# A change to a kernel

A Trainium2 kernel in raw Bass. Each change is traced through the code before it is run; then its result is given, and at the end why.

## The inputs

The reference program's inputs, by name, type and shape:

~~~text
L0_attn_x: float32 [4, 256, 256]
L0_attn_q_kernel: float32 [16, 256, 128]
L0_attn_kv_kernel: float32 [2, 8, 256, 128]
L0_attn_out_kernel: float32 [16, 128, 256]
L0_attn_q_norm_scale: float32 [128]
L0_attn_k_norm_scale: float32 [128]
L0_ffn_w_gate: float32 [256, 1024]
L0_ffn_w_up: float32 [256, 1024]
L0_ffn_w_down: float32 [1024, 256]
L1_attn_W_K: float32 [16, 128, 256]
L1_attn_W_Q: float32 [16, 128, 256]
L1_attn_W_V: float32 [16, 128, 256]
L1_attn_W_O: float32 [256, 2048]
L1_ffn_W1: float32 [1024, 256]
L1_ffn_W2: float32 [256, 1024]
L1_ffn_W3: float32 [1024, 256]
~~~

## The kernel

This version passes the check below. Parts that the changes do not touch are left out, as marked.

~~~python
from contextlib import ExitStack
import concourse.bass as bass
from concourse import mybir
F32 = mybir.dt.float32
F32R = mybir.dt.float32r
U8, U16 = mybir.dt.uint8, mybir.dt.uint16
ALU = mybir.AluOpType
ACT = mybir.ActivationFunctionType
AX_X = mybir.AxisListType.X
P = 128
D = 256
NC = D // P
TOK = 1024
TILES = TOK // P
DH = 128
PAIRS = 8
UNITS = 8 * PAIRS
HID = 1024
LN_EPS = 1e-5
RMS_EPS = 1e-6
ATTN_SCALE = 0.08838834764831845
ROPE_BASE = 10000.0
HIGH = 3.0e38
MASKED = -1.0e30
WA = (1024, 1536)
WA_FFN = 2048
WB = 512
WB_FFN = 1024
FIRST_SLOT, LOOP_FROM, LOOP_STEP, LOOPS, LAST_SLOT = -5, 11, 16, 3, 70
FIRST_TAIL = UNITS - 8 + 7
TAIL_SLOT = UNITS - 4
SECOND_OUTPUT_FROM, SECOND_OUTPUT_TQ = UNITS - 10, UNITS - 6
HI_HI, HI_LO, LO_HI = (0, 0), (0, 1), (1, 0)
PASSES = (HI_HI, HI_LO, LO_HI)
def live(it, c):
    return it is not None or 0 <= c < UNITS
def need(eng, sem, it, c, per=1):
    if it is not None:
        eng.wait_ge(sem, it * (LOOP_STEP * per) + max(c, 1))
    elif c > 0:
        eng.wait_ge(sem, c)
def need_pairs(eng, sem, it, c, per_pair):
    if it is not None:
        eng.wait_ge(sem, it * (2 * per_pair) + c)
    elif c > 0:
        eng.wait_ge(sem, c)
def build(nc, x_in, wa, wax, wb, wdown0, w2t, consts, scales, out):
    with ExitStack() as ctx:
        def sb(name, shape, dt=F32):
            return ctx.enter_context(nc.sbuf_tensor(name, shape, dt))
        def sem(name):
            return ctx.enter_context(nc.semaphore(name))
        bank = [ctx.enter_context(nc.psum_tensor(f"bank{i}", [P, 512], F32)) for i in range(8)]
        S_BANK, PJ_BANK, TQ_BANK, PT_BANK, O_BANK, OP_BANK = 0, 2, 4, 5, 6, 7
        x = sb("x", [P, TILES, D])
        xT = [sb("xT_hi", [P, NC, TOK], F32R), sb("xT_lo", [P, NC, TOK], F32R)]
        xn = sb("xn", [P, 4, D])
        raw_a = sb("raw_a", [P, 2, 1536])
        raw_b = sb("raw_b", [P, 2, WB_FFN])
        a_w = [[sb(f"a_{part}{s}", [P, WA_FFN], F32R) for part in ("hi", "lo")] for s in range(2)]
        b_w = [[sb(f"b_{part}{s}", [P, WB_FFN], F32R) for part in ("hi", "lo")] for s in range(2)]
        qk = sb("qk", [P, 4, TOK])
        v = sb("v", [P, 2, TILES, 2 * DH])
        enc = [sb("enc_hi", [P, 2, TOK], F32R), sb("enc_lo", [P, 2, TOK], F32R)]
        scores = sb("scores", [P, 2, 384])
        probs = sb("probs", [P, 4, 384])
        probs_t = sb("probs_t", [P, 2, 384])
        negmax = sb("negmax", [P, 2, 2])
        rowsum = sb("rowsum", [P, 4, 2])
        rinv = sb("rinv", [P, 4, 2])
        sumsq = sb("sumsq", [P, 2, 3])
        meansq = sb("meansq", [P, 2, 3])
        rms_r = sb("rms_r", [P, TILES, 3])
        rot_a = sb("rot_a", [P, 2, 384])
        rot_b = sb("rot_b", [P, 2, 384])
        cos_t = sb("cos_t", [P, 2, 3, DH])
        sin_t = sb("sin_t", [P, 2, 3, DH])
        cst = sb("cst", [P, 1536])
        scl = sb("scl", [P, 4, DH])
        ident = cst[:, 0:128]
        mask = [cst[:, 768:1152], cst[:, 1152:1536]]
        cos_c = cst[:, 256:512].rearrange("p (i d) -> p i d", i=2)
        sin_c = cst[:, 512:768].rearrange("p (i d) -> p i d", i=2)
        had = cst[:, 128:256]
        zero = sb("zero", [P, 1])
        neg_half = sb("neg_half", [P, TILES])
        ln_stats = sb("ln_stats", [P, 4, 6])
        ln_mv = sb("ln_mv", [P, TILES, 2])
        ln_ve = sb("ln_ve", [P, TILES])
        ln_r = sb("ln_r", [P, TILES])
        gate = sb("gate", [P, 2, 512])
        squares = gate[:, 0, 0:384]
        hid = qk[:, :, :].rearrange("p (b h) t -> p b (h t)", b=2).rearrange("p b (j t) -> p b j t", j=4)
        mag = v[:, 0, :, :].rearrange("p t d -> p (t d)").rearrange("p (j t) -> p j t", j=4)
        hid_late = [v[:, 1, :, :].rearrange("p t d -> p (t d)").rearrange("p (j t) -> p j t", j=4),
                    sb("hid_last", [P, 4, 512])]
        hid_last = hid_late[1]
        work = sb("work", [P, 2560])
        flags = work[:, 0:1024].bitcast(U8).rearrange("p (n t) -> p n t", t=512)
        sums = work[:, 1024:1536].bitcast(U8).rearrange("p (n t) -> p n t", t=512)
        votes = work[:, 1536:2048].bitcast(U8).rearrange("p (n t) -> p n t", t=512)
        flags2, sums2, votes2 = (a.bitcast(U16) for a in (flags, sums, votes))
        encf = [e[:, :, :].rearrange("p h t -> p (h t)").rearrange("p (j t) -> p j t", j=4) for e in enc]
        w2_a = sb("w2_a", [P, 8, D])
        w2_b = work[:, 0:8 * D].rearrange("p (a d) -> p a d", d=D)
        s_x = [sem(f"x_loaded{i}") for i in range(4)]
        s_ident, s_rope, s_mask = sem("identity_loaded"), sem("rotation_loaded"), sem("masks_loaded")
        s_scl, s_w2 = sem("scales_loaded"), sem("w2_loaded")
        s_zero, s_half, s_scq = (sem(n) for n in ("zero_set", "half_set", "qscale_made"))
        s_sin, s_cos, s_second = (sem(n) for n in ("sin_made", "cos_made", "second_head_tables"))
        ln = {n: sem("ln_" + n) for n in ("stats", "mv", "ve", "r", "xn", "turned", "hi", "lo")}
        names = ("scores", "max", "exp", "rinv", "pnorm", "pt", "ptev", "pv", "ehi", "elo", "op", "opadd",
                 "proj", "vproj", "qkev", "vev", "sq", "ss", "ms", "rp", "rot", "radd", "roped", "tq", "tqev",
                 "a0hi", "a0", "ahi", "a", "bhi", "b")
        at = [{n: sem(f"L{L}_{n}") for n in names} for L in range(2)]
        raw_as = [[sem(f"L{L}_raw_a{s}") for s in range(2)] for L in range(2)]
        raw_bs = [[sem(f"L{L}_raw_b{s}") for s in range(2)] for L in range(2)]
        fnames = ("whi", "w", "gate", "up", "silu", "h", "abs", "cmp", "hs", "hi", "lo", "whi2", "w2", "down", "xadd")
        ff = [{n: sem(f"F{f}_{n}") for n in fnames} for f in range(2)]
        s_late, s_late_hi, s_late_lo = (sem("late_columns_" + n) for n in ("loaded", "high", "low"))
        s_bf, s_hadmm, s_hadev = (sem(n) for n in ("butterfly", "had_product", "w2_made"))
        s_out = sem("stored")
        def ffn_pieces(f):
            rest, main = WA_FFN - WA[f], WA[f]
            late = [[(f"x{s}", s, main + c, c) for c in range(0, rest, 512)] for s in range(2)]
            first = [("a9", 1, c, c) for c in range(0, main, 512)]
            ps = first + late[1] if f == 0 else late[0] + late[1] + first
            if f == 1:
                ps += [(f"b{s}", s, c, c) for s in range(2) for c in (0, 512)]
            return ps
        pieces = [ffn_pieces(f) for f in range(2)]
        POOL_PIECES = 2
        def pieces_until(f, last):
            return max(i + 1 for i, p in enumerate(pieces[f]) if p[0] == last)
        def need_pieces(eng, f, last):
            n = pieces_until(f, last)
            if f == 0 and n > POOL_PIECES:
                eng.wait_ge(ff[0]["w2"], n - POOL_PIECES)
            else:
                eng.wait_ge(ff[f]["w"], n)
        def ln_dve_bn(dve, st, t):
            nc.vector.bn_stats(ln_stats[:, t % 4, :], x[:, t, :]).then_inc(ln["stats"], 1)
        def ln_dve_aggr(dve, st, t):
            dve.wait_ge(ln["stats"], 8 * st + t + 1)
            nc.vector.bn_aggr(ln_mv[:, t, :], ln_stats[:, t % 4, :]).then_inc(ln["mv"], 1)
        def ln_dve_ve(dve, st, t):
            dve.wait_ge(ln["mv"], 8 * st + t + 1)
            nc.vector.tensor_scalar(ln_ve[:, t:t + 1], ln_mv[:, t, 1:2], LN_EPS, None, ALU.add).then_inc(ln["ve"], 1)
        def ln_dve_stats(dve, st, *tiles):
            for step in (ln_dve_bn, ln_dve_aggr, ln_dve_ve):
                for t in tiles:
                    step(dve, st, t)
        def ln_dve_stats_two(dve, st, t):
            for step in (ln_dve_bn, ln_dve_aggr):
                for i in (t, t + 1):
                    step(dve, st, i)
            dve.wait_ge(ln["mv"], 8 * st + t + 2)
            nc.vector.tensor_scalar(ln_ve[:, t:t + 2].unsqueeze(2), ln_mv[:, t:t + 2, 1:2], LN_EPS, None,
                                    ALU.add).then_inc(ln["ve"], 2)
        def ln_pool_two(pool, st, t):
            pool.wait_ge(ln["ve"], 8 * st + t + 2)
            nc.gpsimd.tensor_tensor(ln_r[:, t:t + 2], ln_ve[:, t:t + 2], neg_half[:, 0:2], ALU.pow).then_inc(ln["r"], 2)
        def ln_pool(pool, st, t):
            i = 8 * st + t
            pool.wait_ge(ln["ve"], i + 1)
            nc.gpsimd.tensor_tensor(ln_r[:, t:t + 1], ln_ve[:, t:t + 1], neg_half[:, 0:1], ALU.pow).then_inc(ln["r"], 1)
        def ln_dve_scale(dve, st, t):
            i = 8 * st + t
            dve.wait_ge(ln["r"], i + 1)
            if i >= 4:
                dve.wait_ge(ln["turned"], i - 3)
            nc.vector.tensor_scalar(xn[:, t % 4, :], x[:, t, :], ln_mv[:, t, 0:1], ln_r[:, t:t + 1],
                                    ALU.subtract, ALU.mult).then_inc(ln["xn"], 1)
        def ln_pe(pe, st, t, bk):
            i = 8 * st + t
            pe.wait_ge(ln["xn"], i + 1)
            for c in range(NC):
                mm = pe.transpose(bank[bk][:, c * P:(c + 1) * P], xn[:, t % 4, c * P:(c + 1) * P], ident)
            mm.then_inc(ln["turned"], 1)
        def ln_act(act, st, t, bk):
            i = 8 * st + t
            act.wait_ge(ln["turned"], i + 1)
            src = bank[bk][:, 0:D].rearrange("p (c t) -> p c t", c=NC)
            nc.scalar.copy(xT[0][:, :, t * P:(t + 1) * P], src).then_inc(ln["hi"], 1)
        def ln_dve_lo(dve, st, t, bk):
            i = 8 * st + t
            dve.wait_ge(ln["hi"], i + 1)
            src = bank[bk][:, 0:D].rearrange("p (c t) -> p c t", c=NC)
            nc.vector.tensor_tensor(xT[1][:, :, t * P:(t + 1) * P], src, xT[0][:, :, t * P:(t + 1) * P].bitcast(F32),
                                    ALU.subtract).then_inc(ln["lo"], 1)
        def output_bank(m):
            if m < SECOND_OUTPUT_FROM or m % 2:
                return bank[OP_BANK]
            return bank[TQ_BANK if m >= SECOND_OUTPUT_TQ else PJ_BANK]
        def pe_scores(pe, L, it, c):
            s = at[L]
            if live(it, c):
                u = c % 8
                b, hh = u // 2, u % 2
                need(pe, s["max"], it, 2 * c - 2, 2)
                if L == 0:
                    need(pe, s["tqev"], it, c - hh + 2)
                    q, k = hh, 2
                else:
                    need(pe, s["qkev"], it, c - u + 4 * (b // 2) + 2 * hh + 2)
                    q, k = 2 * hh, 2 * hh + 1
                ps = bank[S_BANK + c % 2]
                t0 = b * D
                pe.matmul(ps[:, 0:128], qk[:, q, t0:t0 + 128], qk[:, k, t0:t0 + 128], start=True, stop=True)
                pe.matmul(ps[:, 128:384], qk[:, q, t0 + 128:t0 + 256], qk[:, k, t0:t0 + 256],
                          start=True, stop=True).then_inc(s["scores"], 1)
        def pe_output(pe, L, it, c):
            s = at[L]
            m = c - 6
            if live(it, m):
                t, slot = m % 8, (m // 8) % 2
                need(pe, s["elo"], it, m - t % 2 + 2)
                if t == 0:
                    need_pairs(pe, s["b"], it, 4 * (m // 8 + 1), 4)
                if m == SECOND_OUTPUT_FROM:
                    pe.wait_ge(s["rot" if L == 0 else "qkev"], UNITS - 1)
                elif m == SECOND_OUTPUT_TQ:
                    pe.wait_ge(s["tqev" if L == 0 else "vev"], UNITS)
                elif m > SECOND_OUTPUT_FROM:
                    pe.wait_ge(s["opadd"], m - 1)
                else:
                    need(pe, s["opadd"], it, m)
                for i, (h, (l, r)) in enumerate([(h, p) for h in range(2) for p in PASSES]):
                    mm = pe.matmul(output_bank(m)[:, 0:D], enc[l][:, h, t * P:(t + 1) * P],
                                   b_w[slot][r][:, h * D:(h + 1) * D], start=i == 0, stop=i == 5)
                mm.then_inc(s["op"], 1)
        def pe_turn_probs(pe, L, it, c):
            s = at[L]
            m = c - 2
            if live(it, m):
                need(pe, s["pnorm"], it, 2 * m + 2, 2)
                need(pe, s["ptev"], it, m)
                for j in range(3):
                    mm = pe.transpose(bank[PT_BANK][:, j * P:(j + 1) * P], probs[:, m % 4, j * P:(j + 1) * P], ident)
                mm.then_inc(s["pt"], 1)
        def pe_values(pe, L, it, c):
            s = at[L]
            m = c - 3
            if live(it, m):
                u = m % 8
                b, hh = u // 2, u % 2
                vc = 0 if L == 0 else hh * DH
                need(pe, s["ptev"], it, m + 1)
                need(pe, s["vev"], it, m - hh + 2)
                need(pe, s["elo"], it, m)
                pe.matmul(bank[O_BANK][:, 0:256], v[:, m // 8 % 2, 2 * b, vc:vc + DH], probs_t[:, m % 2, 0:256],
                          start=True, stop=False, skip_group_check=True)
                pe.matmul(bank[O_BANK][:, 128:256], v[:, m // 8 % 2, 2 * b + 1, vc:vc + DH], probs_t[:, m % 2, 256:384],
                          start=False, stop=True, skip_group_check=True).then_inc(s["pv"], 1)
        def pe_turn_heads(pe, L, it, c):
            s = at[L]
            if L == 0:
                m = c + 3
                if live(it, m):
                    need(pe, s["roped"], it, m + 1)
                    need(pe, s["tqev"], it, m)
                    for j in range(3):
                        mm = pe.transpose(bank[TQ_BANK][:, j * P:(j + 1) * P], rot_a[:, m % 2, j * P:(j + 1) * P], ident)
                    mm.then_inc(s["tq"], 1)
        def pe_slot(pe, L, it, c):
            s = at[L]
            if c >= TAIL_SLOT:
# ... lines 268 to 271 left out
                pe_turn_heads(pe, L, it, c)
                return
            if not (L == 1 and it is None and c < 2):
                pe_scores(pe, L, it, c)
            m = c + 5
            if live(it, m):
                t, slot = m % 8, (m // 8) % 2
                if t == 0:
                    if it is None and m == 0:
                        pe.wait_ge(s["a0"], 1 if L == 0 else 4)
                    else:
                        need_pairs(pe, s["a"], it, 4 * (m // 8), 4)
                if it is None and m < 8:
                    ready = m + 1 if L == 0 else 4 * (m // 4 + 1)
                    pe.wait_ge(ln["lo"], 16 * L + ready)
                ps = bank[PJ_BANK + m % 2]
                if L == 0:
                    need(pe, s["rot"], it, m - 1)
                    for i, (g, (l, r)) in enumerate([(g, p) for g in range(NC) for p in PASSES]):
                        mm = pe.matmul(ps[:, :], xT[l][:, g, t * P:(t + 1) * P], a_w[slot][r][:, g * 512:(g + 1) * 512],
                                       start=i == 0, stop=i == 5)
                else:
                    half, w = t // 4, t % 4
                    need(pe, s["qkev"], it, m - 1)
                    for i, (g, (l, r)) in enumerate([(g, p) for g in range(NC) for p in PASSES]):
                        mm = pe.matmul(ps[:, :], a_w[slot][l][:, g * 768 + w * P:g * 768 + (w + 1) * P],
                                       xT[r][:, g, half * 512:(half + 1) * 512], start=i == 0, stop=i == 5)
                mm.then_inc(s["proj"], 1)
            pe_output(pe, L, it, c)
            if L == 1:
                m = c + 5
                if live(it, m):
                    t, slot = m % 8, (m // 8) % 2
                    if it is None and m < 8:
                        pe.wait_ge(ln["lo"], 16 + 4 * (m // 4 + 1))
                    need(pe, s["vev"], it, m)
                    for i, (g, (l, r)) in enumerate([(g, p) for g in range(NC) for p in PASSES]):
                        mm = pe.matmul(bank[TQ_BANK][:, 0:D], xT[l][:, g, t * P:(t + 1) * P],
                                       a_w[slot][r][:, g * 768 + 512:(g + 1) * 768], start=i == 0, stop=i == 5)
                    mm.then_inc(s["vproj"], 1)
            pe_turn_probs(pe, L, it, c)
            pe_values(pe, L, it, c)
            pe_turn_heads(pe, L, it, c)
            if c == TAIL_SLOT - 1:
                pe_scores(pe, L, it, TAIL_SLOT)
        def act_turned(act, L, it, m):
            s = at[L]
            if live(it, m):
                need(act, s["pt"], it, m + 1)
                need(act, s["pv"], it, m - 1)
                nc.scalar.copy(probs_t[:, m % 2, :], bank[PT_BANK][:, 0:384]).then_inc(s["ptev"], 1)
        def act_slot(act, L, it, c):
            s = at[L]
            if c <= TAIL_SLOT:
                act_turned(act, L, it, c - 3)
            m = c - 4
            if live(it, m):
                u = m % 8
                b, hh = u // 2, u % 2
                need(act, s["pv"], it, m + 1)
                need(act, s["op"], it, m - hh - 6)
                nc.scalar.copy(enc[0][:, hh, b * D:(b + 1) * D], bank[O_BANK][:, 0:D]).then_inc(s["ehi"], 1)
            m = c + 4
            if live(it, m):
                t = m % 8
                need(act, s["proj"], it, m + 1)
                if L == 0:
                    need(act, s["ss"], it, m)
                    nc.scalar.activation(squares, bank[PJ_BANK + m % 2][:, 0:384], ACT.Square).then_inc(s["sq"], 1)
                    need(act, s["pv"], it, m - t % 2 - 14)
                    nc.scalar.copy(v[:, m // 8 % 2, t, 0:DH], bank[PJ_BANK + m % 2][:, 384:512]).then_inc(s["vev"], 1)
                else:
                    half, w = t // 4, t % 4
                    need(act, s["scores"], it, m - t + 4 * half - 4)
                    if it is None and m in (0, 2):
                        act.wait_ge(ff[0]["down"], 4 + 2 * m)
                    nc.scalar.copy(qk[:, w, half * 512:(half + 1) * 512], bank[PJ_BANK + m % 2][:, :]).then_inc(s["qkev"], 1)
                    if it is None and m == 3:
                        ln_act(act, 2, 6, LN2_BANK[6])
                        ln_act(act, 2, 7, LN2_BANK[7])
                    need(act, s["vproj"], it, m + 1)
                    need(act, s["pv"], it, m - t % 2 - 14)
                    if it is None and m == 0:
                        act.wait_ge(ff[0]["cmp"], 12)
                    elif it is None and m == 8:
                        act.wait_ge(ff[0]["down"], 12)
                    nc.scalar.copy(v[:, m // 8 % 2, t, :], bank[TQ_BANK][:, 0:D]).then_inc(s["vev"], 1)
            if L == 0:
                m = c + 2
                if live(it, m):
                    t = m % 8
                    need(act, s["tq"], it, m + 1)
                    need(act, s["scores"], it, m - t % 2 - 6)
                    nc.scalar.copy(qk[:, 0:3, t * P:(t + 1) * P],
                                   bank[TQ_BANK][:, 0:384].rearrange("p (a t) -> p a t", a=3)).then_inc(s["tqev"], 1)
            if c >= TAIL_SLOT:
                act_turned(act, L, it, c - 2)
            if live(it, c):
                need(act, s["pt"], it, c - 3)
                for r, (c0, c1) in enumerate(((0, 128), (128, 384))):
                    need(act, s["max"], it, 2 * c + 1 + r, 2)
                    nc.scalar.activation(probs[:, c % 4, c0:c1], scores[:, c % 2, c0:c1], ACT.Exp,
                                         bias=negmax[:, c % 2, r:r + 1], scale=-1.0,
                                         accum_out=rowsum[:, c % 4, r:r + 1]).then_inc(s["exp"], 1)
        def dve_normalise(dve, L, it, c):
            s, m = at[L], c - 1
            if live(it, m):
                need(dve, s["exp"], it, 2 * m + 2, 2)
                nc.vector.reciprocal(rinv[:, m % 4, :], rowsum[:, m % 4, :]).then_inc(s["rinv"], 1)
                need(dve, s["rinv"], it, m + 1)
                for r, (c0, c1) in enumerate(((0, 128), (128, 384))):
                    nc.vector.tensor_scalar(probs[:, m % 4, c0:c1], probs[:, m % 4, c0:c1], rinv[:, m % 4, r:r + 1], None,
                                            ALU.mult).then_inc(s["pnorm"], 1)
        def dve_residual(dve, L, it, c):
            s, m = at[L], c - 7
            if live(it, m):
                need(dve, s["op"], it, m + 1)
                nc.vector.tensor_tensor(x[:, m % 8, :], output_bank(m)[:, 0:D], x[:, m % 8, :], ALU.add).then_inc(s["opadd"], 1)
        def dve_enc_lo(dve, L, it, c):
            s, m = at[L], c - 4
            if live(it, m):
                w = m % 8
                need(dve, s["ehi"], it, m + 1)
                dst = slice((w // 2) * D, (w // 2 + 1) * D)
                nc.vector.tensor_tensor(enc[1][:, w % 2, dst], bank[O_BANK][:, 0:D], enc[0][:, w % 2, dst].bitcast(F32),
                                        ALU.subtract).then_inc(s["elo"], 1)
        def dve_scores_wait(dve, L, it, c):
            s = at[L]
            if live(it, c):
                need(dve, s["scores"], it, c + 1)
                need(dve, s["exp"], it, 2 * c - 2, 2)
                if L == 0:
                    need(dve, s["rp"], it, c - c % 2 + 2)
        def dve_maxima(dve, L, it, c):
            s = at[L]
            if live(it, c):
                b, hh = c % 8 // 2, c % 2
                for r, (c0, c1) in enumerate(((0, 128), (128, 384))):
                    scale = rms_r[:, 2 * b + r, hh:hh + 1] if L == 0 else -float(DH) ** -0.5
                    nc.vector.tensor_tensor_reduce(out=scores[:, c % 2, c0:c1], in0=bank[S_BANK + c % 2][:, c0:c1],
                                                   in1=mask[L][:, c0:c1], scale=scale, scalar=HIGH, op0=ALU.add, op1=ALU.min,
                                                   accum_out=negmax[:, c % 2, r:r + 1]).then_inc(s["max"], 1)
        def dve_slot(dve, L, it, c):
            s = at[L]
            if c < TAIL_SLOT:
                dve_normalise(dve, L, it, c)
                dve_residual(dve, L, it, c)
                dve_scores_wait(dve, L, it, c)
                dve_enc_lo(dve, L, it, c)
                dve_maxima(dve, L, it, c)
            else:
                if c < UNITS:
                    dve_residual(dve, L, it, c)
                    dve_enc_lo(dve, L, it, c)
                    dve_scores_wait(dve, L, it, c)
                    dve_maxima(dve, L, it, c)
                    dve_normalise(dve, L, it, c)
                return
            m = c + 4
            if live(it, m):
                t = m % 8
                if L == 0:
                    ps = bank[PJ_BANK + m % 2]
                    need(dve, s["sq"], it, m + 1)
                    nc.vector.reduce_sum(sumsq[:, m % 2, :], squares.rearrange("p (a d) -> p a d", a=3),
                                         AX_X).then_inc(s["ss"], 1)
                    need(dve, s["vev"], it, m + 1)
                    need(dve, s["tq"], it, m - 1)
                    nc.vector.tensor_tensor(rot_a[:, m % 2, :], ps[:, 0:384],
                                            cos_t[:, t % 2, :, :].rearrange("p a d -> p (a d)"), ALU.mult)
                    need(dve, s["ss"], it, m + 1)
                    need(dve, s["rp"], it, m - 1)
                    nc.vector.tensor_scalar(meansq[:, m % 2, :], sumsq[:, m % 2, :], 1.0 / DH, RMS_EPS,
                                            ALU.mult, ALU.add).then_inc(s["ms"], 1)
                    need(dve, s["radd"], it, m - 1)
                    nc.vector.tensor_tensor(
                        rot_b[:, m % 2, :].rearrange("p (a h d) -> p a h d", a=3, h=2),
                        ps[:, 0:384].rearrange("p (a h d) -> p a h d", a=3, h=2)[:, :, ::-1, :],
                        sin_t[:, t % 2, :, :].rearrange("p a (h d) -> p a h d", h=2), ALU.mult).then_inc(s["rot"], 1)
        def split(hi, lo, src, eng, s_hi, wait, s_lo):
            nc.gpsimd.tensor_tensor(hi, src, zero[:, 0:1].broadcast_to(list(src.shape)), ALU.add).then_inc(s_hi, 1)
            wait()
            nc.gpsimd.tensor_tensor(lo, src, hi.bitcast(F32), ALU.subtract).then_inc(s_lo, 1)
        def pool_slot(pool, L, it, c):
            s = at[L]
            if L == 0:
                m = c + 3
                if live(it, m):
                    t = m % 8
                    need(pool, s["ms"], it, m + 1)
                    need(pool, s["max"], it, 2 * (m - t % 2) - 12, 2)
                    nc.gpsimd.tensor_tensor(rms_r[:, t, :], meansq[:, m % 2, :], neg_half[:, 0:3], ALU.pow).then_inc(s["rp"], 1)
                    need(pool, s["rot"], it, m + 1)
                    nc.gpsimd.tensor_tensor(rot_a[:, m % 2, :], rot_a[:, m % 2, :], rot_b[:, m % 2, :],
                                            ALU.add).then_inc(s["radd"], 1)
                    need(pool, s["radd"], it, m + 1)
                    need(pool, s["rp"], it, m + 1)
                    nc.gpsimd.tensor_tensor(rot_a[:, m % 2, 256:384], rot_a[:, m % 2, 256:384],
                                            rms_r[:, t, 2:3].broadcast_to([P, DH]), ALU.mult).then_inc(s["roped"], 1)
            m = c + 5
            second = L == 1 and it is None and -2 <= c < 2
            if second or (it is not None or 8 <= m < 64) and m % 2 == 0:
                pair, part = (1, c + 2) if second else (m // 8 + 1, m % 8 // 2)
# ... lines 475 to 497 left out
        def slots(eng, L, body, head, tail):
            for c in range(FIRST_SLOT, LOOP_FROM):
                body(eng, L, None, c)
                head(c)
            with eng.Fori(0, LOOPS) as it:
                for j in range(LOOP_STEP):
                    body(eng, L, it, LOOP_FROM + j)
            for c in range(LOOP_FROM + LOOP_STEP * LOOPS, LAST_SLOT + 1):
                body(eng, L, None, c)
                tail(c - FIRST_TAIL)
        def pe_gate_up(pe, f, k, tiles=range(4)):
# ... lines 509 to 511 left out
            for j in tiles:
# ... lines 513 to 528 left out
                elif i == 0:
                    pe.wait_ge(L["max"], 2 * UNITS)
                    if f == 1:
                        pe.wait_ge(s_hadev, 4)
                elif i == 1:
                    pe.wait_ge(L["rot" if f == 0 else "qkev"], UNITS)
                else:
                    pe.wait_ge(L["ptev"], UNITS)
                    pe.wait_ge(ln["lo"], base + 4)
                for up in range(2):
# ... lines 539 to 544 left out
                if k == 0:
                    for tile in ((4,), (5, 6), (7,), ())[j]:
                        if tile == 4:
                            pe.wait_ge(L["elo"], UNITS)
                        elif tile == 5:
                            pe.wait_ge(L["opadd"], UNITS)
                        else:
                            pe.wait_ge(ln["lo"], base + tile - 1)
                        ln_pe(pe, 2 * f + 1, tile, 6 + tile % 2)
        def hidden(f, k, j):
            return hid_late[k - 2][:, j, :] if f == 0 and k >= 2 else hid[:, k % 2, j, :]
# ... lines 556 to 583 left out
        def down_bank(f, d):
            return (bank[6], bank[7], *((bank[0], bank[1]) if f == 0 else (bank[2], bank[3])))[d % (2 if d < 12 else 4)]
        def pe_last_down0(pe, tt):
            if tt == 0:
                pe.wait_ge(ff[0]["xadd"], 12)
                pe.wait_ge(ff[0]["h"], 16)
            for j in range(4):
                if tt == 0:
                    pe.wait_ge(ff[0]["hs"], 12 + j + 1)
                mm = pe.matmul(down_bank(0, 12 + tt)[:, 0:D], hidden(0, 3, j)[:, tt * P:(tt + 1) * P],
                               raw_b[:, 1, j * D:(j + 1) * D], start=j == 0, stop=j == 3)
            mm.then_inc(ff[0]["down"], 1)
# ... lines 596 to 609 left out
        def pe_hadamard(pe, q):
            pe.wait_ge(at[1]["max"], 2 * UNITS)
            pe.wait_ge(s_bf, 6)
            if q >= 2:
                pe.wait_ge(s_hadev, q - 1)
            pe.matmul(bank[S_BANK + q % 2][:, :], had, w2_b[:, 2 * q:2 * q + 2, :].rearrange("p a d -> p (a d)"),
                      start=True, stop=True).then_inc(s_hadmm, 1)
        LN2_BANK = (2, 3, 4, 5, 6, 7, 5, 6)
        def pe_ffn0(pe):
# ... lines 619 to 630 left out
        def pe_ffn1(pe):
            pe_gate_up(pe, 1, 0)
            for k in range(1, 4):
                pe_gate_up(pe, 1, k, (0, 1))
                pe_down(pe, 1, k - 1)
                pe_gate_up(pe, 1, k, (2, 3))
            pe_last_down1(pe)
        def act_silu(act, f, i):
            s = ff[f]
            act.wait_ge(s["gate"], i + 1)
            if i >= 2:
                act.wait_ge(s["h"], i - 1)
            nc.scalar.activation(gate[:, i % 2, :], bank[2 * (i % 3)][:, :], ACT.Silu).then_inc(s["silu"], 1)
# ... lines 644 to 656 left out
        def act_hi(act, k, tiles=range(4)):
            if k == 0:
                act.wait_ge(at[1]["op"], UNITS)
            else:
                act.wait_ge(ff[1]["down"], 4 * k)
            for j in tiles:
                act.wait_ge(ff[1]["h"], 4 * k + j + 1)
                nc.scalar.copy(encf[0][:, j, :], hid[:, k % 2, j, :]).then_inc(ff[1]["hi"], 1)
        def act_hadamard(act, q):
            act.wait_ge(s_hadmm, q + 1)
            nc.scalar.mul(w2_a[:, 2 * q:2 * q + 2, :].rearrange("p a d -> p (a d)"), bank[S_BANK + q % 2][:, :],
                          float(HID) ** -0.5).then_inc(s_hadev, 1)
        def act_abs(act, i):
            k, j = i // 4, i % 4
            act.wait_ge(ff[0]["h"], i + 1)
            if i == 0:
                act.wait_ge(at[0]["pv"], UNITS)
            elif k and j == 0:
                act.wait_ge(ff[0]["cmp"], 3 * k)
            nc.scalar.activation(mag[:, j, :], hidden(0, k, j), ACT.Abs).then_inc(ff[0]["abs"], 1)
# ... lines 677 to 707 left out
        def dve_hidden(dve, f, i):
# ... lines 709 to 712 left out
            if i == 0:
                dve.wait_ge(at[f]["scores"], UNITS)
            if i == 8 and f == 0:
                dve.wait_ge(at[0]["pv"], UNITS)
            if k >= 2 and f == 1:
                dve.wait_ge(s["hi"], 4 * k - 8 + j + 1)
# ... lines 719 to 735 left out
        def dve_xadd(dve, f, k, tt):
            s = ff[f]
            d, t = 4 * k + tt, 4 * (k // 2) + tt
            dve.wait_ge(s["down"], d + 1)
            nc.vector.tensor_tensor(x[:, t, :], down_bank(f, d)[:, 0:D], x[:, t, :], ALU.add).then_inc(s["xadd"], 1)
            if f == 0 and k == 1:
                dve.wait_ge(s["xadd"], d + 1)
                ln_dve_stats(dve, 2, t)
        s_sum, s_vote = sem("beaten_sums"), sem("votes")
        def dve_compare(dve, k, n):
            s = ff[0]
            dve.wait_ge(s["abs"], 4 * k + (3 if n == 0 else 4))
            if n < 2:
                a, b = mag[:, 0:2, :], mag[:, 2 + n, :].unsqueeze(1).broadcast_to([P, 2, 512])
            else:
                a, b = mag[:, 0::2, :], mag[:, 1::2, :]
            nc.vector.tensor_tensor(flags[:, 2 * n:2 * n + 2, :], a, b, ALU.is_ge).then_inc(s["cmp"], 1)
        def dve_count(dve, k, step):
            if step == 0:
                dve.wait_ge(ff[0]["cmp"], 3 * k + 3)
                nc.vector.tensor_scalar(flags2[:, 6:8, :], flags2[:, 4:6, :], -1.0, 257.0, ALU.mult, ALU.add).then_inc(s_sum, 1)
                nc.vector.tensor_tensor(sums2[:, 0:2, :], flags2[:, 0:2, :], flags2[:, 2:4, :], ALU.add).then_inc(s_sum, 1)
                nc.vector.tensor_tensor(sums2[:, 2:4, :], flags2[:, 0:4:2, :], flags2[:, 1:4:2, :], ALU.add).then_inc(s_sum, 1)
            else:
                dve.wait_ge(s_sum, 3 * k + 3)
                nc.vector.tensor_tensor(votes2[:, 0:2, :], sums2[:, 0:2, :], flags2[:, 4:8:2, :], ALU.add).then_inc(s_vote, 1)
                nc.vector.tensor_tensor(votes2[:, 2:4, :], sums2[:, 2:4, :], flags2[:, 7:3:-2, :], ALU.add).then_inc(s_vote, 1)
        def dve_keep(dve, k, half):
            j = 2 * half
            dve.wait_ge(s_vote, 2 * k + half + 1)
            h = hidden(0, k, slice(j, j + 2))
            nc.vector.scalar_tensor_tensor(out=h, in0=votes[:, j:j + 2, :], scalar=1.5, in1=h, op0=(ALU.is_ge, ALU.is_lt)[half],
                                           op1=ALU.mult).then_inc(ff[0]["hs"], 2)
        def act_piece(act, n):
            hi, _, source = piece_views(act, 0, n)
            nc.scalar.copy(hi, source).then_inc(ff[0]["whi2"], 1)
        def dve_piece(dve, n):
            hi, lo, source = piece_views(dve, 0, n)
            dve.wait_ge(ff[0]["whi2"], n - POOL_PIECES + 1)
            nc.vector.tensor_tensor(lo, source, hi.bitcast(F32), ALU.subtract).then_inc(ff[0]["w2"], 1)
        A0 = WA[1] // 4
        def act_next_a(act):
            act.wait_ge(raw_as[1][0], 16)
            act.wait_ge(ff[0]["up"], 12)
            for part in range(4):
                cs = slice(part * A0, (part + 1) * A0)
                nc.scalar.copy(a_w[0][0][:, cs], raw_a[:, 0, cs]).then_inc(at[1]["a0hi"], 1)
        def dve_next_a(dve, *parts):
            for part in parts:
                cs = slice(part * A0, (part + 1) * A0)
                dve.wait_ge(at[1]["a0hi"], part + 1)
                nc.vector.tensor_tensor(a_w[0][1][:, cs], raw_a[:, 0, cs], a_w[0][0][:, cs].bitcast(F32),
                                        ALU.subtract).then_inc(at[1]["a0"], 1)
        def dve_ffn0(dve):
            dve_ln_hidden(dve, 0)
# ... lines 791 to 826 left out
        def dve_ffn1_lo(dve, k, tiles=range(4)):
            s = ff[1]
            for j in tiles:
                dve.wait_ge(s["hi"], 4 * k + j + 1)
                nc.vector.tensor_tensor(encf[1][:, j, :], hid[:, k % 2, j, :], encf[0][:, j, :].bitcast(F32),
                                        ALU.subtract).then_inc(s["lo"], 1)
        def dve_ffn1(dve):
            dve_ln_hidden(dve, 1)
# ... lines 835 to 849 left out
        def piece_views(eng, f, n):
            what, slot, col, src = pieces[f][n]
            L = at[f]
# ... lines 853 to 857 left out
            elif what == "a9":
                eng.wait_ge(raw_as[f][1], 16 * 5)
                eng.wait_ge(L["proj"], UNITS)
                if f == 1:
                    eng.wait_ge(L["vproj"], UNITS)
                source, dst = raw_a[:, slot, src:src + 512], a_w[slot]
            else:
                eng.wait_ge(L["op"], UNITS - 8 * (1 - slot))
                eng.wait_ge(s_hadev, 4)
                a = 4 * slot + src // D
# ... lines 868 to 870 left out
        def pool_piece(pool, f, n):
            hi, lo, source = piece_views(pool, f, n)
            split(hi, lo, source, pool, ff[f]["whi"], lambda: pool.wait_ge(ff[f]["whi"], n + 1), ff[f]["w"])
        def pool_piece_lo(pool, f, n):
            hi, lo, source = piece_views(pool, f, n)
            pool.wait_ge(ff[f]["whi"], n + 1)
            nc.gpsimd.tensor_tensor(lo, source, hi.bitcast(F32), ALU.subtract).then_inc(ff[f]["w"], 1)
        def late_tile(part, j):
            return part.rearrange("p (u c) -> p u c", u=2)[:, :, j * P:(j + 1) * P]
        def act_late_hi(act, j):
            act.wait_ge(s_late, 32)
            src = late_tile(hid_last[:, 0:2, :].rearrange("p j t -> p (j t)"), j)
            nc.scalar.copy(late_tile(a_w[0][0][:, HID:2 * HID], j), src).then_inc(s_late_hi, 1)
        def pool_late_lo(pool, j):
            pool.wait_ge(s_late_hi, j + 1)
            src = late_tile(hid_last[:, 0:2, :].rearrange("p j t -> p (j t)"), j)
            hi = late_tile(a_w[0][0][:, HID:2 * HID], j).bitcast(F32)
            nc.gpsimd.tensor_tensor(late_tile(a_w[0][1][:, HID:2 * HID], j), src, hi, ALU.subtract).then_inc(s_late_lo, 1)
        def act_piece_hi(act, f, n):
            hi, _, source = piece_views(act, f, n)
            nc.scalar.copy(hi, source).then_inc(ff[f]["whi"], 1)
        def pool_tail(pool, f):
            def tail(t):
                if t >= 0:
                    ln_pool(pool, 2 * f + 1, t)
                if f == 0:
                    if t == 0:
                        pool_late_lo(pool, 0)
                    elif t >= 5:
                        pool_late_lo(pool, t - 4)
                    if t == 7:
                        pool_piece_lo(pool, 0, 0)
                        pool_piece_lo(pool, 0, 1)
            return tail
        def pool_head0(c):
            if c in (-3, -2):
                ln_pool_two(nc.gpsimd, 0, 10 + 2 * c)
        def pool_head(c):
# ... lines 909 to 914 left out
            if 5 <= c <= 10:
# ... lines 916 to 922 left out
                nc.gpsimd.tensor_tensor(b[:, :, n % 2, :], a[:, :, 0, :], a[:, :, 1, :],
                                        (ALU.add, ALU.subtract)[n % 2]).then_inc(s_bf, 1)
            if 9 <= c <= 10:
                pool_piece(nc.gpsimd, 1, c - 9)
        block = ctx.enter_context(nc.Block())
        @block.sync
        def _(sp):
# ... lines 930 to 932 left out
            for L in range(2):
                s = at[L]
                def load_a(it, pair):
                    slot = pair % 2
                    if L == 1 and it is None and pair < 2:
                        if pair == 1:
                            need_pieces(sp, 0, "a9")
                    if it is None and pair == 2:
                        sp.wait_ge(s["a0"], 1 if L == 0 else 4)
                    else:
                        need_pairs(sp, s["a"], it, 4 * (pair - 2), 4)
                    n = pair if it is None else it * 2 + pair
                    if not (L == 0 and it is None and pair == 0):
                        sp.dma_start(raw_a[:, slot, 0:WA[L]], wa[L][n]).then_inc(raw_as[L][slot], 16)
                def load_b(it, pair):
                    slot = pair % 2
                    n = pair if it is None else it * 2 + pair
                    if L == 1 and it is None and pair < 2:
                        sp.wait_ge(ff[0]["down"], 12 + 4 * pair)
                    if it is not None or pair < PAIRS:
                        need_pairs(sp, s["b"], it, 4 * (pair - 1), 4)
                        sp.dma_start(raw_b[:, slot, 0:WB], wb[L][n]).then_inc(raw_bs[L][slot], 16)
                def load(it, pair):
                    load_a(it, pair)
                    load_b(it, pair)
# ... lines 958 to 965 left out
                def load_late():
                    late = (WA_FFN - WA[L]) // 512
                    for h in range(2):
                        sp.dma_start(hid_last[:, late * h:late * (h + 1), :].rearrange("p j t -> p (j t)"),
                                     wax[L][h]).then_inc(s_late, 16)
# ... lines 971 to 1017 left out
        QA = WA[0] // 4
        @block.scalar
        def _(act):
# ... lines 1021 to 1025 left out
            act.wait_ge(raw_as[0][0], 16)
            nc.scalar.copy(a_w[0][0][:, 0:WA[0]], raw_a[:, 0, 0:WA[0]]).then_inc(at[0]["a0hi"], 1)
            for t in range(2):
                ln_act(act, 0, t, 4 + t)
            act.wait_ge(s_sin, 1)
            nc.scalar.copy(sin_t[:, :, 1, :], sin_t[:, :, 0, :]).then_inc(s_second, 1)
            act.wait_ge(s_cos, 1)
            nc.scalar.copy(cos_t[:, :, 1, :], cos_t[:, :, 0, :]).then_inc(s_second, 1)
            for L in range(2):
                def head(c):
                    if L == 0 and c == -4:
# ... lines 1037 to 1039 left out
                        for part in range(4):
                            cs = slice(part * QA, (part + 1) * QA)
                            nc.scalar.copy(a_w[1][0][:, cs], raw_a[:, 1, cs]).then_inc(at[0]["ahi"], 1)
                    elif L == 0 and -2 <= c < 2:
                        ln_act(act, 0, c + 6, 6 + c % 2)
# ... lines 1045 to 1047 left out
                def tail(t):
                    if 2 <= t < 6:
                        if t == 2:
                            act.wait_ge(at[L]["proj"], UNITS)
                            if L == 1:
                                act.wait_ge(at[L]["vproj"], UNITS)
                        ln_act(act, 2 * L + 1, t - 2, PJ_BANK + t % 2)
                    if L == 1 and 2 <= t < 6:
# ... lines 1056 to 1065 left out
        def _(dve):
# ... lines 1067 to 1069 left out
            ln_dve_scale(dve, 0, 1)
            dve.wait_ge(at[0]["a0hi"], 1)
            nc.vector.tensor_tensor(a_w[0][1][:, 0:WA[0]], raw_a[:, 0, 0:WA[0]], a_w[0][0][:, 0:WA[0]].bitcast(F32),
                                    ALU.subtract).then_inc(at[0]["a0"], 1)
            ln_dve_lo(dve, 0, 0, 4)
            ln_dve_lo(dve, 0, 1, 5)
# ... lines 1076 to 1089 left out
            for L in range(2):
                def tail(t):
# ... lines 1092 to 1098 left out
                    if t > 0:
                        dve_residual(dve, L, None, c)
                        ln_dve_scale(dve, st, t - 1)
                    dve.wait_ge(at[L]["opadd"], UNITS - 8 + t + 1)
                    ln_dve_bn(dve, st, t)
                    if 2 <= t < 6:
# ... lines 1105 to 1107 left out
                def head(c):
# ... lines 1109 to 1124 left out
                    if L == 0 and -3 <= c < 1:
                        cs = slice((c + 3) * QA, (c + 4) * QA)
                        dve.wait_ge(at[0]["ahi"], c + 4)
                        nc.vector.tensor_tensor(a_w[1][1][:, cs], raw_a[:, 1, cs], a_w[1][0][:, cs].bitcast(F32),
                                                ALU.subtract).then_inc(at[0]["a"], 1)
                    if L == 1 and c == -4:
                        dve_count(dve, 3, 1)
# ... lines 1132 to 1147 left out
        def _(pe):
# ... lines 1149 to 1151 left out
            for L in range(2):
# ... lines 1153 to 1175 left out
                def tail(t):
                    if L == 1 and 1 <= t < 5:
                        pe_hadamard(pe, t - 1)
                    if 1 <= t < 5:
                        if t == 1:
                            pe.wait_ge(at[L]["rot" if L == 0 else "qkev"], UNITS)
                            pe.wait_ge(at[L]["opadd"], SECOND_OUTPUT_TQ - 1)
                        elif t >= 3:
                            pe.wait_ge(ln["lo"], 8 * (2 * L + 1) + t - 2)
                        ln_pe(pe, 2 * L + 1, t - 1, PJ_BANK + (t - 1) % 2)
# ... lines 1186 to 1206 left out
def kernel(**inputs):
# ... lines 1208 to 1211 left out
    def rows(w):
        return w.reshape(NC, P, -1).transpose(1, 0, 2)
# ... lines 1214 to 1218 left out
    def by_four(w):
        return w.reshape(D, 2, P, 4).transpose(0, 1, 3, 2).reshape(D, 2, 4 * P)
# ... lines 1221 to 1238 left out
    d = {n: nc.dram_tensor(f"in_{n}", v.shape, F32, kind="ExternalInput").ap() for n, v in arrays.items()}
    out = nc.dram_tensor("out", (TOK, D), F32, kind="ExternalOutput").ap()
# ... lines 1241 to 1245 left out
~~~

## The check

Each version is built for the chip and then run in the instruction-level simulator with its race detector on. The run must end, and the outputs must be finite and agree with the reference within bounds. A version can fail by a data race, a semaphore race, a deadlock, NaN or inf, wrong values, a read of memory that it has not written, or a refusal by the build. The simulator fills memory that was never written with NaN and refuses most reads of bytes that still belong to an earlier tile.

## Change 1, to the kernel above

~~~diff
--- before.py
+++ after.py
@@ -30,6 +30,7 @@
 FIRST_TAIL = UNITS - 8 + 7
 TAIL_SLOT = UNITS - 4
 SECOND_OUTPUT_FROM, SECOND_OUTPUT_TQ = UNITS - 10, UNITS - 6
+SPLIT_VALUES = UNITS - 8
 HI_HI, HI_LO, LO_HI = (0, 0), (0, 1), (1, 0)
 PASSES = (HI_HI, HI_LO, LO_HI)
 def live(it, c):
@@ -44,6 +45,8 @@
         eng.wait_ge(sem, it * (2 * per_pair) + c)
     elif c > 0:
         eng.wait_ge(sem, c)
+def in_parts(L, it, m):
+    return L == 1 and (it is not None or m < SPLIT_VALUES)
 def build(nc, x_in, wa, wax, wb, wdown0, w2t, consts, scales, out):
     with ExitStack() as ctx:
         def sb(name, shape, dt=F32):
@@ -71,10 +74,6 @@
         sumsq = sb("sumsq", [P, 2, 3])
         meansq = sb("meansq", [P, 2, 3])
         rms_r = sb("rms_r", [P, TILES, 3])
-        rot_a = sb("rot_a", [P, 2, 384])
-        rot_b = sb("rot_b", [P, 2, 384])
-        cos_t = sb("cos_t", [P, 2, 3, DH])
-        sin_t = sb("sin_t", [P, 2, 3, DH])
         cst = sb("cst", [P, 1536])
         scl = sb("scl", [P, 4, DH])
         ident = cst[:, 0:128]
@@ -102,6 +101,19 @@
         flags2, sums2, votes2 = (a.bitcast(U16) for a in (flags, sums, votes))
         encf = [e[:, :, :].rearrange("p h t -> p (h t)").rearrange("p (j t) -> p j t", j=4) for e in enc]
         w2_a = sb("w2_a", [P, 8, D])
+        with ExitStack() as first_layer:
+            def sb0(name, shape):
+                return first_layer.enter_context(nc.sbuf_tensor(name, shape, F32))
+            rot_a = sb0("rot_a", [P, 2, 384])
+            rot_b = sb0("rot_b", [P, 2, 384])
+            cos_t = sb0("cos_t", [P, 2, 3, DH])
+            sin_t = sb0("sin_t", [P, 2, 3, DH])
+        v_early = sb("v_early", [P, 2, 2, 512], F32R)
+        turned = sb("turned", [P, 2, 2, 256], F32R)
+        def v_part(part, slot, e):
+            if e < 2:
+                return v_early[:, slot, part, e * D:(e + 1) * D]
+            return b_w[slot][part][:, WB + (e - 2) * D:WB + (e - 1) * D]
         w2_b = work[:, 0:8 * D].rearrange("p (a d) -> p a d", d=D)
         s_x = [sem(f"x_loaded{i}") for i in range(4)]
         s_ident, s_rope, s_mask = sem("identity_loaded"), sem("rotation_loaded"), sem("masks_loaded")
@@ -111,7 +123,7 @@
         ln = {n: sem("ln_" + n) for n in ("stats", "mv", "ve", "r", "xn", "turned", "hi", "lo")}
         names = ("scores", "max", "exp", "rinv", "pnorm", "pt", "ptev", "pv", "ehi", "elo", "op", "opadd",
                  "proj", "vproj", "qkev", "vev", "sq", "ss", "ms", "rp", "rot", "radd", "roped", "tq", "tqev",
-                 "a0hi", "a0", "ahi", "a", "bhi", "b")
+                 "a0hi", "a0", "ahi", "a", "bhi", "b", "ptlo", "vlo")
         at = [{n: sem(f"L{L}_{n}") for n in names} for L in range(2)]
         raw_as = [[sem(f"L{L}_raw_a{s}") for s in range(2)] for L in range(2)]
         raw_bs = [[sem(f"L{L}_raw_b{s}") for s in range(2)] for L in range(2)]
@@ -221,6 +233,8 @@
                     pe.wait_ge(s["rot" if L == 0 else "qkev"], UNITS - 1)
                 elif m == SECOND_OUTPUT_TQ:
                     pe.wait_ge(s["tqev" if L == 0 else "vev"], UNITS)
+                    if L == 1:
+                        pe.wait_ge(s["vlo"], UNITS // 2)
                 elif m > SECOND_OUTPUT_FROM:
                     pe.wait_ge(s["opadd"], m - 1)
                 else:
@@ -235,6 +249,8 @@
             if live(it, m):
                 need(pe, s["pnorm"], it, 2 * m + 2, 2)
                 need(pe, s["ptev"], it, m)
+                if L == 1:
+                    need(pe, s["ptlo"], it, m if it is not None else min(m, SPLIT_VALUES))
                 for j in range(3):
                     mm = pe.transpose(bank[PT_BANK][:, j * P:(j + 1) * P], probs[:, m % 4, j * P:(j + 1) * P], ident)
                 mm.then_inc(s["pt"], 1)
@@ -248,8 +264,15 @@
                 need(pe, s["ptev"], it, m + 1)
                 need(pe, s["vev"], it, m - hh + 2)
                 need(pe, s["elo"], it, m)
-                pe.matmul(bank[O_BANK][:, 0:256], v[:, m // 8 % 2, 2 * b, vc:vc + DH], probs_t[:, m % 2, 0:256],
-                          start=True, stop=False, skip_group_check=True)
+                if in_parts(L, it, m):
+                    need(pe, s["ptlo"], it, m + 1)
+                    need_pairs(pe, s["vlo"], it, (m - hh + 2) // 2, 4)
+                    for i, (l, r) in enumerate(PASSES):
+                        pe.matmul(bank[O_BANK][:, 0:256], v_part(l, m // 8 % 2, b)[:, vc:vc + DH], turned[:, r, m % 2, :],
+                                  start=i == 0, stop=False, skip_group_check=True)
+                else:
+                    pe.matmul(bank[O_BANK][:, 0:256], v[:, m // 8 % 2, 2 * b, vc:vc + DH], probs_t[:, m % 2, 0:256],
+                              start=True, stop=False, skip_group_check=True)
                 pe.matmul(bank[O_BANK][:, 128:256], v[:, m // 8 % 2, 2 * b + 1, vc:vc + DH], probs_t[:, m % 2, 256:384],
                           start=False, stop=True, skip_group_check=True).then_inc(s["pv"], 1)
         def pe_turn_heads(pe, L, it, c):
@@ -305,6 +328,7 @@
                     if it is None and m < 8:
                         pe.wait_ge(ln["lo"], 16 + 4 * (m // 4 + 1))
                     need(pe, s["vev"], it, m)
+                    need_pairs(pe, s["vlo"], it, (m + 1) // 2, 4)
                     for i, (g, (l, r)) in enumerate([(g, p) for g in range(NC) for p in PASSES]):
                         mm = pe.matmul(bank[TQ_BANK][:, 0:D], xT[l][:, g, t * P:(t + 1) * P],
                                        a_w[slot][r][:, g * 768 + 512:(g + 1) * 768], start=i == 0, stop=i == 5)
@@ -319,7 +343,11 @@
             if live(it, m):
                 need(act, s["pt"], it, m + 1)
                 need(act, s["pv"], it, m - 1)
-                nc.scalar.copy(probs_t[:, m % 2, :], bank[PT_BANK][:, 0:384]).then_inc(s["ptev"], 1)
+                if in_parts(L, it, m):
+                    nc.scalar.copy(turned[:, 0, m % 2, :], bank[PT_BANK][:, 0:256])
+                    nc.scalar.copy(probs_t[:, m % 2, 256:384], bank[PT_BANK][:, 256:384]).then_inc(s["ptev"], 1)
+                else:
+                    nc.scalar.copy(probs_t[:, m % 2, :], bank[PT_BANK][:, 0:384]).then_inc(s["ptev"], 1)
         def act_slot(act, L, it, c):
             s = at[L]
             if c <= TAIL_SLOT:
@@ -355,6 +383,8 @@
                         act.wait_ge(ff[0]["cmp"], 12)
                     elif it is None and m == 8:
                         act.wait_ge(ff[0]["down"], 12)
+                    if t % 2 == 0:
+                        nc.scalar.copy(v_part(0, m // 8 % 2, t // 2), bank[TQ_BANK][:, 0:D])
                     nc.scalar.copy(v[:, m // 8 % 2, t, :], bank[TQ_BANK][:, 0:D]).then_inc(s["vev"], 1)
             if L == 0:
                 m = c + 2
@@ -395,6 +425,12 @@
                 dst = slice((w // 2) * D, (w // 2 + 1) * D)
                 nc.vector.tensor_tensor(enc[1][:, w % 2, dst], bank[O_BANK][:, 0:D], enc[0][:, w % 2, dst].bitcast(F32),
                                         ALU.subtract).then_inc(s["elo"], 1)
+        def dve_turned_lo(dve, L, it, m):
+            s = at[L]
+            if live(it, m) and in_parts(L, it, m):
+                need(dve, s["ptev"], it, m + 1)
+                nc.vector.tensor_tensor(turned[:, 1, m % 2, :], bank[PT_BANK][:, 0:256], turned[:, 0, m % 2, :].bitcast(F32),
+                                        ALU.subtract).then_inc(s["ptlo"], 1)
         def dve_scores_wait(dve, L, it, c):
             s = at[L]
             if live(it, c):
@@ -416,6 +452,7 @@
             if c < TAIL_SLOT:
                 dve_normalise(dve, L, it, c)
                 dve_residual(dve, L, it, c)
+                dve_turned_lo(dve, L, it, c - 3)
                 dve_scores_wait(dve, L, it, c)
                 dve_enc_lo(dve, L, it, c)
                 dve_maxima(dve, L, it, c)
@@ -430,6 +467,10 @@
             m = c + 4
             if live(it, m):
                 t = m % 8
+                if L == 1 and t % 2 == 0:
+                    need(dve, s["vev"], it, m + 1)
+                    nc.vector.tensor_tensor(v_part(1, m // 8 % 2, t // 2), bank[TQ_BANK][:, 0:D],
+                                            v_part(0, m // 8 % 2, t // 2).bitcast(F32), ALU.subtract).then_inc(s["vlo"], 1)
                 if L == 0:
                     ps = bank[PJ_BANK + m % 2]
                     need(dve, s["sq"], it, m + 1)
~~~

### Trace

1. Hunks in order.
- `SPLIT_VALUES` = 56. `in_parts` is true for L=1 in the loop, or at m < 56.
- `rot_a`, `rot_b`, `cos_t`, `sin_t` move into an inner stack that closes. `v_early` and `turned` (F32R) are allocated after it. `v_part` takes tiles e<2 from `v_early`, e≥2 from `b_w[slot][part]` columns 512:1024.
- Semaphores `ptlo`, `vlo` are added.
- PE: `vlo` ≥ 32 at output 58; `ptlo` before the transposes into bank 5; three F32R passes for the even value tile into bank 6; `vlo` before `vproj` in bank 4.
- ACT: a split copy of bank 5, and an extra copy of even value tiles.
- DVE: `dve_turned_lo`, and a value low part at the end of the slot.

2. Space. The four old tensors take 4 × 3072 = 12288 bytes. `v_early` is 2·2·512·4 = 8192 and `turned` 2·2·256·4 = 4096, together 12288. Large tensors excluding these sum to 198656, small ones to about 484, so the peak is near 211428 bytes. The usable figure in the Trainium skill's SBUF page is about 208 KiB = 212992. Net growth is zero, so the fit is that of the version that builds. Semaphores come to about 136, below the 256 on the core, of which some are reserved.

3. Does layer 1 write the overlaid bytes while layer 0 still uses them? The first writer is ACT at L=1, c=-4, m=0, into `v_early`. ACT earlier waited `tq` up to 64 for `tqev`. PE transposed unit 63 after `roped` 64, Pool made that after `rot` 64, and DVE issued the `rot` instruction behind its cosine multiply. That chain covers `rot_a`, `rot_b`, `cos_t` and `sin_t`. `turned` is first written at c=3. Closed.

4. Does anything else own `b_w` columns 512:1024? Attention output reads `h*D:(h+1)*D`, at most 512, and `WB` is 512. `ffn_pieces(0)` has only a9 and x1. `ffn_pieces(1)` has b0 and b1: the code waits `L["op"]` ≥ 56 for slot 0 and ≥ 64 for slot 1. Slot 0's last use is units 48..55, whose outputs need their `pv`; slot 1's last low part comes before `vlo` 32, which PE awaits at output 58. Closed. The end of `piece_views` is partly left out.

5. `vlo` counts. One increment per even m gives 4 per pair, 8 per loop trip, 32 in all; `need_pairs(..., 4)` adds 8·it. For `vproj` m the demand is (m+1)//2: m=1 needs 1 (tile 0), m=5 needs 3 (0, 2, 4), m=16 needs 8. That is exactly the even tiles below m. For values, (m-hh+2)//2: m=0,1 need 1; m=8 needs 5; m=55 needs 28, the tile 54. Correct.

6. `ptlo` counts. DVE handles m=c-3 at slot c. In the loop c=11..58, so m=8..55; before it m=0..7. Total 56. `in_parts` returns True on every looped trip; is unit 56 ever caught by it? `pe_values` and `act_turned` use c-3, reaching 55 at c=58. `pe_turn_probs` uses c-2, reaching 56 there, with the wait 2·16+24 = 56, which is met. After the loop `min(m, 56)` holds it at 56. Closed.

7. Bank 5 and `turned`. ACT reads the bank after `pt`, then increments `ptev` on the second copy; the first copy has no increment. The Trainium skill's PSUM page calls the ScalarE queue strict FIFO. The passing code relies on the same shape for `rot_a` (multiply without an increment, a later DVE one signals). That is only a likeness; both copies read the same bank, equally behind `pt`, and the second is queued behind the first in one pipeline. DVE then waits `ptev` m+1, and PE overwrites the bank only after `ptlo` m. Reuse of `turned[m%2]` is guarded by ACT's `pv` ≥ m-1, which retires unit m-2; DVE inherits it through `ptev`.

8. Bank 4. DVE reads after `vev` m+1, when both ACT copies are behind it; PE writes m+1 only after `vlo` covers m, so ACT cannot read m+1 beside DVE. Odd m involve no DVE. Reuse of `v_part` slots: ACT waits `pv` ≥ m-14 at even t, retiring units m-16 and m-15, whose values also waited `vlo`. Closed.

9. Operands. PE gets F32R on both sides of each pass, `v_part(l)` [128,128] and `turned[:, r]` [128,256]; pairings are hi·hi, hi·lo, lo·hi. Output is 256 columns, one bank. Only the first matmul has `start=True`; the fp32 one adds on columns 128:256, whose bits the passes set. `v_part(.., b)` holds tile t=2b, matching `t // 2`. DVE subtracts with one PSUM input. Values agree with the old product.

10. Deadlock in steady state. PE slot c, `vproj` c+5, needs `vlo` from DVE slot c. That needs scores c (earlier in the same PE slot), `op` from PE slot c-1, `ptev` c-2 and `ehi` c-3 from ACT slot c, which rest on PE slot c-1, and `vev` c+5, resting on `vproj` c+4 of PE slot c-1. `pe_turn_probs` of slot c needs `ptlo` from DVE slot c as well. No cycle.

11. The head of layer 1. `pe_slot` skips scores for c<2. PE slot 0 `vproj` m=5 needs `vlo` 3, and DVE slot 0 issues the third only after `scores` ≥ 1. If scores 0 were issued after PE slot 0, this would be a cycle. The issuing line is in the left-out PE head. Scores 0 and 1 need only `qkev` 2 and 4, ready by slot -1, and PE slot -1 already waits `ln["lo"]` 24, so the last use of banks 0 and 1 is past. An earlier place is possible; the printed lines do not fix it.

12. DVE slots -4 and -2 now wait `vev` 1 and 3, ahead of DVE head work. ACT slot -4 waits `cmp` 12 there, while `dve_count(3, 1)` at head -4 needs `cmp` 12 through its step 0, so the compares probably come earlier. ACT slot -2 waits `down` 8, long past. ACT's `ln_act` for tiles 6 and 7 sits at slot -1, behind these. Tiles 4 and 5 are in left-out heads. No cycle is shown.

13. Weighing. Counts, banks, overlays and operands all close. The riskiest new access is the write over `rot_a` through `v_early`, closed by ACT's earlier `need(act, s["tq"], it, m + 1)`. The remaining doubt is a deadlock at the layer-1 head in unseen lines. The forecast is a pass.

Verdict before the run: it passes the check (chance of passing: 77 in 100).

### Result

The version passed the check. It also gave the right result on a Trainium2 chip.

## Why change 1 passed

A near version failed with a data race:

~~~text
PsumBankConflict: PSUM bank conflict (core 0): DVE READ(bank4) and the earlier Activation READ(bank4) both use PSUM bank 4, partitions 0-31, and nothing orders them: the earlier instruction is Activation instruction #527 and engine DVE is only synchronized with Activation instructions through #526.
Prior Instruction I-1796 : ACT TensorCopy out=[dt.float32@v_set:[[4096, 128], [1, 256]]] in=[dt.float32@bank4_set:[[512, 128], [1, 256]]]  update:S[L1_vev]++1
[cut]
~~~

From that version to this one:

~~~diff
--- before.py
+++ after.py
@@ -124,5 +124,5 @@
         names = ("scores", "max", "exp", "rinv", "pnorm", "pt", "ptev", "pv", "ehi", "elo", "op", "opadd",
                  "proj", "vproj", "qkev", "vev", "sq", "ss", "ms", "rp", "rot", "radd", "roped", "tq", "tqev",
-                 "a0hi", "a0", "ahi", "a", "bhi", "b", "pthi", "ptlo", "vhi", "vlo")
+                 "a0hi", "a0", "ahi", "a", "bhi", "b", "ptlo", "vlo")
         at = [{n: sem(f"L{L}_{n}") for n in names} for L in range(2)]
         raw_as = [[sem(f"L{L}_raw_a{s}") for s in range(2)] for L in range(2)]
@@ -345,5 +345,5 @@
                 need(act, s["pv"], it, m - 1)
                 if in_parts(L, it, m):
-                    nc.scalar.copy(turned[:, 0, m % 2, :], bank[PT_BANK][:, 0:256]).then_inc(s["pthi"], 1)
+                    nc.scalar.copy(turned[:, 0, m % 2, :], bank[PT_BANK][:, 0:256])
                     nc.scalar.copy(probs_t[:, m % 2, 256:384], bank[PT_BANK][:, 256:384]).then_inc(s["ptev"], 1)
                 else:
@@ -385,5 +385,5 @@
                         act.wait_ge(ff[0]["down"], 12)
                     if t % 2 == 0:
-                        nc.scalar.copy(v_part(0, m // 8 % 2, t // 2), bank[TQ_BANK][:, 0:D]).then_inc(s["vhi"], 1)
+                        nc.scalar.copy(v_part(0, m // 8 % 2, t // 2), bank[TQ_BANK][:, 0:D])
                     nc.scalar.copy(v[:, m // 8 % 2, t, :], bank[TQ_BANK][:, 0:D]).then_inc(s["vev"], 1)
             if L == 0:
@@ -429,5 +429,5 @@
             s = at[L]
             if live(it, m) and in_parts(L, it, m):
-                need(dve, s["pthi"], it, m + 1)
+                need(dve, s["ptev"], it, m + 1)
                 nc.vector.tensor_tensor(turned[:, 1, m % 2, :], bank[PT_BANK][:, 0:256], turned[:, 0, m % 2, :].bitcast(F32),
                                         ALU.subtract).then_inc(s["ptlo"], 1)
@@ -469,5 +469,5 @@
                 t = m % 8
                 if L == 1 and t % 2 == 0:
-                    need_pairs(dve, s["vhi"], it, m // 2 + 1, 4)
+                    need(dve, s["vev"], it, m + 1)
                     nc.vector.tensor_tensor(v_part(1, m // 8 % 2, t // 2), bank[TQ_BANK][:, 0:D],
                                             v_part(0, m // 8 % 2, t // 2).bitcast(F32), ALU.subtract).then_inc(s["vlo"], 1)
~~~

The place that could break is bank 4. For an even layer-1 value tile, ACT reads that bank twice: once into `v_part(0, ...)`, then into `v[:, m // 8 % 2, t, :]`. DVE reads it for the low part. This version keeps them apart with `need(dve, s["vev"], it, m + 1)`. `vev` is incremented by the second copy, so both ACT reads are complete before the DVE read. PE refills the bank for m+1 only after `need_pairs(pe, s["vlo"], it, (m + 1) // 2, 4)`.

The near version incremented `vhi` on the first copy and DVE waited for that. The message names the exposed pair: Activation instruction #527, the copy into `v_set` that updates `L1_vev`, while DVE is synchronized only through #526. Both accesses are reads. The deciding rule is in the message and in the Trainium skill's PSUM page: two engines on one bank and quadrant collide, reads against reads included.

Bank 5 had the same form with `pthi`. Here `ptev` sits on its second copy, and DVE waits for `ptev`. No message names bank 5, so a conflict there is likely, not run.

The overlay of `rot_a` and its neighbours holds because ACT finished layer 0's `tq` waits first.

The trace in hindsight. The forecast was right. Step 8 decided it: DVE reads bank 4 after `vev` m+1, when both ACT copies are behind it. Step 7 gave the matching order for bank 5, but leaned partly on a likeness to the `rot_a` multiply. Its one-pipeline argument covers an ACT copy that has no increment of its own, and the passing run accepts it. Recounted and confirmed: 211428 bytes, 136 semaphores, 56 `ptlo` and 32 `vlo` increments. Steps 11 and 12 rested on left-out lines for the place of scores 0 and 1 and for the compares. The pass settles their deadlock doubt for the simulator, and the correct chip run settles it for that run. The close of step 4 also rested on the partly unseen `piece_views`.

To carry over. When one engine reads a PSUM bank and quadrant several times and another engine then reads that bank and quadrant too, check that the second engine's wait covers the first engine's last read, not only the read whose result it needs.
